# A change to a kernel

A Trainium2 kernel in raw Bass. Each change is traced through the code before it is run; then its result is given, and at the end why.

## The inputs

From the reference program:

~~~python
kernel_name = 'mk_decoder_preln_d1_seqx_r4_d7a339'
~~~

The reference program's inputs, by name, type and shape:

~~~text
x: float32 [8, 256, 512]
ctx_2048: float32 [8, 256, 512]
L0_attn_q_w: float32 [512, 512]
L0_attn_q_b: float32 [512]
L0_attn_k_w: float32 [512, 512]
L0_attn_k_b: float32 [512]
L0_attn_v_w: float32 [512, 512]
L0_attn_v_b: float32 [512]
L0_attn_o_w: float32 [512, 512]
L0_attn_o_b: float32 [512]
L0_xattn_ssm_kernel: float32 [32, 512]
L0_xattn_D: float32 [32]
L0_ffn_gate_weight: float32 [16, 512]
L0_ffn_expert_bias: float32 [16]
L0_ffn_gate_proj: float32 [16, 256, 512]
L0_ffn_up_proj: float32 [16, 256, 512]
L0_ffn_down_proj: float32 [16, 512, 256]
L0_ffn_shared_gate: float32 [256, 512]
L0_ffn_shared_up: float32 [256, 512]
L0_ffn_shared_down: float32 [512, 256]
~~~

## The kernel

This version passes the check below. Parts that the changes do not touch are left out, as marked.

~~~python
from contextlib import ExitStack
import numpy as np
import concourse.bass as bass
from concourse import mybir
F32 = mybir.dt.float32
F32R = mybir.dt.float32r
I32 = mybir.dt.int32
U32 = mybir.dt.uint32
ALU = mybir.AluOpType
ACT = mybir.ActivationFunctionType
AX_X = mybir.AxisListType.X
AX_XY = mybir.AxisListType.XY
P = 128
B, S, D = 8, 256, 512
NT = B * S // P
TPB = S // P
DC = D // P
HEADS, HD = 16, 32
CH, CD = 32, 8
NPAIR = CD * (CD + 1) // 2
GPD = P // HD
NE, I_FF = 16, 256
IC = I_FF // P
TOPK = 4
SLOT_T = 4
SLOT = SLOT_T * P
NSLOT = B * S * TOPK // SLOT + NE - 1
NFULL = B * S * TOPK // SLOT
NROW = NSLOT * SLOT
NCOL = NROW // P
# ... lines 31 to 36 left out
YGAP = 64
def decoder_program(nc, x, ctx2, qwT, kwT, vwT, owT, q_b, k_b, v_b, o_b, ssm, dskip, gateT, ebias,
                    gu_w, dn_w, c_ident, c_block, c_head, c_lt4, c_tri, c_free, c_slotk,
                    c_tok, out):
    with ExitStack() as ctx:
        def sb(name, shape, dt=F32):
            return ctx.enter_context(nc.sbuf_tensor(name, shape, dt))
        def sem(name):
            return ctx.enter_context(nc.semaphore(name))
# ... lines 46 to 51 left out
        PS = ctx.enter_context(nc.psum_tensor("PS", [P, 8, 512], F32))
        X = sb("X", [P, NT, D])
        ident = sb("ident", [P, P])
# ... lines 55 to 58 left out
        qER = sb("qER", [P, 2, DC, S])
# ... lines 60 to 70 left out
        WH = sb1("WH", [P, 4, DC, D], F32R)
        WL = sb1("WL", [P, 4, DC, D], F32R)
# ... lines 73 to 92 left out
        KV = sb1("KV", [P, DC, P + GPD])
# ... lines 94 to 109 left out
        w_hi = sem("w_hi")
        w_lo = sem("w_lo")
# ... lines 112 to 133 left out
        def wait_apart(eng, semaphore, value):
            if eng.engine not in passed:
                passed[eng.engine] = sem(f"passed_{len(passed)}")
            eng.wait_ge(semaphore, value)
            eng.sem_inc(passed[eng.engine], 1)
# ... lines 139 to 143 left out
        def products(pool, i, k):
# ... lines 145 to 149 left out
            nc.gpsimd.tensor_tensor(o[:, :, 0:4 * CD].rearrange("p a (s j) -> p a s j", s=4),
                                    a[:, :, 0:CD].unsqueeze(2).broadcast_to([P, LB, 4, CD]), shifted,
                                    ALU.mult).then_inc(prod_done[k], 1)
            nc.gpsimd.tensor_tensor(o[:, :, 4 * CD:], a[:, :, 0:4], a[:, :, 4:8], ALU.mult).then_inc(prod_done[k], 1)
# ... lines 154 to 157 left out
        def convolve(pe, i, k, chunks=range(DC)):
# ... lines 159 to 161 left out
            for c in chunks:
                for m in range(c + 1):
                    mm = pe.matmul(PS[:, DC * k + c].rearrange("p (b n) -> p b n", n=YGAP)[:, :, 0:NPAIR],
                                   Tz[k][:, (c - m) * P:(c - m + 1) * P], prod[k][:, m], start=(m == 0), stop=(m == c))
                mm.then_inc(conv_ps[k], 1)
        @block_.sync
        def _(sp):
# ... lines 169 to 173 left out
            sp.dma_start(ident[:], c_ident).then_inc(x_in[0], 16)
# ... lines 175 to 205 left out
        def rstd(pool, ln, b):
            wait_apart(pool, mvs[ln], TPB * (b + 1))
            nc.gpsimd.tensor_scalar(ve[ln][:], mv[ln][:, :, 1], LN_EPS, None, ALU.add).then_inc(ves[ln], 1)
# ... lines 209 to 211 left out
        def _(pool):
# ... lines 213 to 217 left out
            pool.wait_ge(w_hi, 2)
            nc.gpsimd.tensor_tensor(WL[:, 1], wstage[:, 1], WH[:, 1].bitcast(F32), ALU.subtract).then_inc(ko_lo, 1)
            rstd(pool, 0, 1)
            pool.wait_ge(w_hi, 4)
            nc.gpsimd.tensor_tensor(WL[:, 3], wstage[:, 3], WH[:, 3].bitcast(F32), ALU.subtract).then_inc(ko_lo, 1)
            pool.wait_ge(ssm_in, 32)
            nc.gpsimd.tensor_tensor(kpad[:, P - 1:P], kpad[:, P - 1:P], dsk[:], ALU.add).then_inc(kpad_done, 1)
# ... lines 225 to 235 left out
        def _(act):
            def split_hi(i):
                act.wait_ge(w_in[i], 16)
                act.activation(WH[:, i], wstage[:, i], ACT.Copy).then_inc(w_hi, 1)
# ... lines 240 to 289 left out
        def _(dve):
# ... lines 291 to 300 left out
            def ln_norm(ln, b):
                dve.wait_ge(rss[ln], b + 1)
                dve.wait_ge(trs[ln], TPB * b)
                for t in range(TPB):
                    dve.tensor_scalar(xn[ln][:, t], X[:, TPB * b + t], mv[ln][:, t, 0:1], rs[ln][:, t:t + 1],
                                      ALU.subtract, ALU.mult).then_inc(xns[ln], 1)
            def x_lo(b):
                for t in range(TPB):
                    dve.wait_ge(xT_hi, TPB * b + t + 1)
                    dve.tensor_tensor(xTl[:, :, t * P:(t + 1) * P], PS[:, 6 + t].rearrange("p (c n) -> p c n", c=DC),
                                      xTh[:, :, t * P:(t + 1) * P].bitcast(F32), ALU.subtract).then_inc(xT_lo, 1)
            def qp(b):
                dve.wait_ge(q_act, (DC + 1) * (b + 1))
                dve.tensor_tensor(qpT[:], qE[:], qR[:], ALU.add).then_inc(qp_done, 1)
            def k_bias(b):
                for t in range(TPB):
                    dve.wait_ge(k_ps, TPB * b + t + 1)
                    dve.tensor_tensor(kt[:, t], PS[:, t], kb[:], ALU.add).then_inc(kt_done, 1)
# ... lines 319 to 321 left out
            def k_phi(b):
                for t in range(TPB):
                    dve.wait_ge(k_act, TPB * b + t + 1)
                    dve.scalar_tensor_tensor(out=kp[:, t], in0=kt[:, t], scalar=0.0, in1=kE[:, t], op0=ALU.max,
                                             op1=ALU.add).then_inc(kp_done, 1)
            def v_bias(b):
                for t in range(TPB):
                    dve.wait_ge(v_ps, TPB * b + t + 1)
                    dve.tensor_tensor(v1[:, t, :, 0:P], PS[:, 2 + t].rearrange("p (c n) -> p c n", c=DC),
                                      vb[:].rearrange("p (c n) -> p c n", c=DC), ALU.add).then_inc(v_done, 1)
            def kv_mask(b):
                dve.wait_ge(kv_ps, b + 1)
                for h in range(2):
                    ps = PS[:, 4 + h, 0:2 * (P + 1)].rearrange("p (c n) -> p c n", c=2)
                    dve.tensor_tensor(KV[:, 2 * h:2 * h + 2, 0:P], ps[:, :, 0:P],
                                      block[:].unsqueeze(1).broadcast_to([P, 2, P]), ALU.mult).then_inc(kv_done, 1)
                    dve.tensor_tensor(KV[:, 2 * h:2 * h + 2, P:], ps[:, :, P:P + 1].broadcast_to([P, 2, GPD]),
                                      headm[:].unsqueeze(1).broadcast_to([P, 2, GPD]), ALU.mult).then_inc(kv_done, 1)
            def att_norm(b):
                dve.wait_ge(att_ps, TPB * (b + 1))
                dve.tensor_scalar(dn[:].rearrange("p (k c h) -> p k c h", k=2 * TPB, c=2),
                                  PS[:, 0:2 * TPB, 0:2 * (P + GPD)].rearrange("p k (c n) -> p k c n", c=2)[:, :, :, P:],
                                  ATT_EPS, None, ALU.add).then_inc(dn_done, 1)
# ... lines 345 to 347 left out
                for k in range(2 * TPB):
                    half = at[:].rearrange("p t (k n) -> p (t k) n", k=2)[:, k]
                    dve.tensor_tensor(half.rearrange("p (c h n) -> p c h n", c=2, n=HD),
# ... lines 351 to 353 left out
                                      .broadcast_to([P, 2, GPD, HD]), ALU.mult).then_inc(at_done, 1)
            def a_lo(b):
                for t in range(TPB):
                    dve.wait_ge(aT_hi, TPB * b + t + 1)
                    dve.tensor_tensor(aTl[:, :, t * P:(t + 1) * P], PS[:, 6 + t].rearrange("p (c n) -> p c n", c=DC),
                                      aTh[:, :, t * P:(t + 1) * P].bitcast(F32), ALU.subtract).then_inc(aT_lo, 1)
            def x_add(b):
                for t in range(TPB):
                    dve.wait_ge(o_ps, TPB * b + t + 1)
                    dve.tensor_tensor(xo[:, t], PS[:, 6 + t], ob[:], ALU.add).then_inc(xo_done, 1)
                for t in range(TPB):
                    dve.wait_ge(xo_done, TPB * b + t + 1)
                    dve.tensor_tensor(X[:, TPB * b + t], X[:, TPB * b + t], xo[:, t], ALU.add).then_inc(x1_done, 1)
# ... lines 367 to 391 left out
            def w_lo_part(i):
                dve.wait_ge(w_hi, i + 1)
                dve.tensor_tensor(WL[:, i], wstage[:, i], WH[:, i].bitcast(F32), ALU.subtract).then_inc(w_lo, 1)
# ... lines 395 to 397 left out
            dve.tensor_scalar(nqb[:], qb[:], -1.0, None, ALU.mult).then_inc(nqb_done, 1)
# ... lines 399 to 410 left out
        def _(pe):
# ... lines 412 to 421 left out
            def qproj(b):
# ... lines 423 to 425 left out
                for c in range(DC):
                    o = PS[:, 4 + c // 2, (c % 2) * S:(c % 2 + 1) * S]
                    for hc in range(DC):
                        w = (0, hc, slice(c * P, (c + 1) * P))
                        mm = three_pass(pe, o, WH[(slice(None),) + w], WL[(slice(None),) + w], xTh[:, hc], xTl[:, hc],
                                        hc == 0, hc == DC - 1)
                    mm.then_inc(q_ps, 1)
            def token_proj(i, srch, srcl, bank, done):
                for t in range(TPB):
                    for c in range(DC):
                        ts = slice(t * P, (t + 1) * P)
                        mm = three_pass(pe, PS[:, bank + t], srch[:, c, ts], srcl[:, c, ts], WH[:, i, c], WL[:, i, c],
                                        c == 0, c == DC - 1)
                    mm.then_inc(done, 1)
# ... lines 440 to 451 left out
            def kv(b):
# ... lines 453 to 455 left out
                for c in range(DC):
                    o = PS[:, 4 + c // 2, (c % 2) * (P + 1):(c % 2 + 1) * (P + 1)]
                    for t in range(TPB):
                        mm = pe.matmul(o, kp[:, t, c * P:(c + 1) * P], v1[:, t, c], start=(t == 0), stop=(t == TPB - 1))
                mm.then_inc(kv_ps, 1)
            def att(b):
                pe.wait_ge(kv_done, 4 * (b + 1))
                pe.wait_ge(qp_done, b + 1)
                for t in range(TPB):
                    for c in range(DC):
                        o = PS[:, 2 * t + c // 2, (c % 2) * (P + GPD):(c % 2 + 1) * (P + GPD)]
                        mm = pe.matmul(o, qpT[:, c, t * P:(t + 1) * P], KV[:, c], start=True, stop=True)
                    mm.then_inc(att_ps, 1)
            def t2(b):
                pe.wait_ge(xns[1], TPB * (b + 1))
                pe.wait_ge(xo_done, TPB * (b + 1))
                pe.wait_ge(xT_lo, TPB * (b + 3) if not isinstance(b, int) else TPB * min(b + 3, B))
                transpose_tiles(xn[1], 6, trs[1])
            def step(b, first=False, last=False):
# ... lines 475 to 482 left out
                pe.wait_ge(w_lo, 2)
# ... lines 484 to 493 left out
            pe.wait_ge(w_hi, 1)
            pe.wait_ge(w_lo, 1)
# ... lines 496 to 543 left out
        with nc.Block() as block_:
# ... lines 545 to 572 left out
            def _(pool):
# ... lines 574 to 583 left out
                nc.gpsimd.tensor_tensor(gw_hl[:, :, 1], gw[:], gw_hl[:, :, 0].bitcast(F32), ALU.subtract).then_inc(fixed_lo, 1)
# ... lines 585 to 611 left out
            def _(dve):
                def shifted_by(ap, offset, dims):
                    return bass.AP(tensor=ap.tensor, offset=ap.offset + offset, ap=[ap.ap[0], ap.ap[1]] + dims)
                def terms_ahead(i, k):
# ... lines 616 to 621 left out
                    dve.tensor_tensor(t[:, :, :, :, 0], y[:, :, 0:4 * CD].rearrange("p a (s j) -> p a s j", s=4),
                                      shifted_by(q, 0, [[1, 4], [1, CD]]), ALU.mult).then_inc(y_read[k], 1)
                    half = y[:, :, 4 * CD:NPAIR]
                    dve.tensor_tensor(t[:, :, 3, :, 1].rearrange("p a (t j) -> p a t j", t=2),
                                      half.unsqueeze(2).broadcast_to([P, LB, 2, 4]),
                                      q[:, :, 4:12].rearrange("p a (t j) -> p a t j", t=2), ALU.mult).then_inc(y_read[k], 1)
                def terms_behind(i, k):
                    y, q = Y[k][:].rearrange("p a s n -> p a (s n)"), Q2[k][:]
                    t = term[k][:].rearrange("p s a j u -> p a s j u")
                    dve.tensor_tensor(t[:, :, 0:3, :, 1], shifted_by(y, WRAP - 1, [[YROW - 1, 3], [1, CD]]),
                                      shifted_by(q, CD - 1, [[-1, 3], [1, CD]]), ALU.mult).then_inc(term_behind, 1)
                def reduce(i, k):
                    dve.wait_ge(y_read[k], 2 * (i + 1))
                    wait_apart(dve, term_behind, 2 * i + k + 1)
                    dve.tensor_reduce(QYh[:, :, bass.ds((2 * i + k) * CD, CD)], term[k][:].rearrange("p s a j u -> p a j s u"),
                                      AX_XY, ALU.add).then_inc(reduced, 1)
# ... lines 638 to 654 left out
        NG = NT // SLOT_T
        NX = 3
# ... lines 657 to 662 left out
        def xT(g, low):
            return in_halves(xT01, QYr, g, low)
        def y_shared(g):
            return in_halves(y01, QY, g, 0)
        xTh5, xTl5 = xT(0, 1), xT(1, 1)
# ... lines 668 to 671 left out
        sg5 = [sb(f"sg5{c}", [P, SLOT]) for c in range(IC)]
        hh5 = [sb(f"hh5{c}", [P, SLOT]) for c in range(IC)]
        hTh5 = sb("hTh5", [P, IC, SLOT], F32R)
        hTl5 = sb("hTl5", [P, IC, SLOT], F32R)
# ... lines 676 to 682 left out
        table_row = sb("table_row", [P, 1])
        eb = sb("eb", [P, NE])
        lt4 = sb("lt4", [P, 4, 4])
        tri = sb("tri", [P, P])
# ... lines 687 to 693 stand in the diff
        MB = sb("MB", [P, NT, NE])
        g_hi, g_lo = sb("g_hi", [P, NT * 4, 2]), sb("g_lo", [P, NT * 4, 2])
        g_a, g_b, g_c, GS = (sb(n, [P, NT * 4]) for n in ("g_a", "g_b", "g_c", "GS"))
        g_gt, g_eq = sb("g_gt", [P, NT, 4, 4]), sb("g_eq", [P, NT, 4, 4])
        V8 = sb("V8", [P, NT, 8])
        I8 = sb("I8", [P, NT, 8], U32)
# ... lines 700 to 715 stand in the diff
        LOW, HIF, TOKV = (sb(n, [P, NT, TOPK]) for n in ("LOW", "HIF", "TOKV"))
        LAST = sb("LAST", [P, 1], I32)
        SLE = xn3[2][:, 0:NSLOT * NE].rearrange("p (s e) -> p s e", e=NE)
        ESF = sb("ESF", [P, NSLOT])
        IDX = sb("IDX", [P, NCOL], U32)
        WPOS = sb("WPOS", [P, NCOL])
        ES = sb("ES", [P, NSLOT], I32)
        MORE = sb("MORE", [P, 1], I32)
        HOT = 2
        lowhot = [Tzr[k][:].rearrange("p (r n) -> p r n", r=TOPK) for k in range(HOT)]
        colhot = [C2r[k][:].rearrange("p a j -> p (a j)")[:, 0:TOPK * NCOL]
                  .rearrange("p (r n) -> p r n", r=TOPK) for k in range(HOT)]
        r_in, es_done = sem("r_in"), sem("es_done")
# ... lines 729 to 733 left out
        lg_done, score_done, chain = sem("lg_done"), sem("score_done"), sem("route_step")
        sel_done, we_done, count_ps = sem("sel_done"), sem("we_done"), sem("count_ps")
        low_hot, col_hot, hot_used, idx_ready = sem("low_hot"), sem("col_hot"), sem("hot_used"), sem("idx_ready")
        w_in5 = [sem("gate_up0_in"), sem("gate_up1_in"), sem("down_in")]
        w_hi5, w_lo5 = sem("expert_hi"), sem("expert_lo")
        idx_done, idy_done, xg_in, add_out = sem("idx_done"), sem("idy_done"), sem("xg_in"), sem("add_out")
        xT_ps5, xT_hi5, xT_lo5 = sem("xT_ps5"), sem("xT_hi5"), sem("xT_lo5")
# ... lines 741 to 746 stand in the diff
        def bank_chunks(bank):
            return PS[:, bank].rearrange("p (c n) -> p c n", c=DC)
        def tile_columns(i):
            return slice((i % SLOT_T) * P, (i % SLOT_T + 1) * P)
        def expert_part(w, part):
            return gu_part(w, part) if part < IC else w[:, DC:].rearrange("p c n -> p (c n)")
# ... lines 753 to 756 left out
        with nc.Block() as block_:
            @block_.sync
            def _(sp):
                sp.dma_start(eb[:], bass.AP(tensor=ebias.tensor, offset=0, ap=[[0, P], [1, NE]])).then_inc(r_in, 16)
                for dst, src in ((lt4, c_lt4), (tri, c_tri), (free, c_free), (slotk, c_slotk), (tok, c_tok)):
                    sp.dma_start(dst[:], src).then_inc(r_in, 16)
# ... lines 763 to 766 left out
                sp.dma_start(xs_d[0:B * S].rearrange("(t p) n -> p t n", p=P)[:, :, D:], WE[:]).then_inc(we_out, 16)
# ... lines 768 to 798 left out
                store_group(NG - 1)
# ... lines 800 to 808 left out
            def _(pool):
                def rstd3(i):
                    k = i % 4
                    wait_apart(pool, mv3s, i + 1)
                    nc.gpsimd.tensor_scalar(ve3[k][:], mv3[k][:, 1:2], LN_EPS, None, ALU.add).then_inc(ve3s, 1)
                    pool.wait_ge(ve3s, i + 1)
                    nc.gpsimd.tensor_tensor(rs3[k][:], ve3[k][:], nhalf[:, 0:1], ALU.pow).then_inc(rs3s, 1)
# ... lines 816 to 822 stand in the diff
                    nc.gpsimd.tensor_tensor(hTl5[:, c], hh5[c][:], hTh5[:, c].bitcast(F32), ALU.subtract).then_inc(h_lo5, 1)
                def gathers(s, first=False):
                    if not first:
                        wait_apart(pool, xT_ps5, DC * s)
# ... lines 827 to 833 left out
                def weights(s):
                    wait_apart(pool, xg_in, 16 * SLOT_T * (s + 1))
                    e = expert_of(pool, s)
                    nc.gpsimd.tensor_copy(WPOS[:, bass.ds(SLOT_T * s, SLOT_T)].unsqueeze(2), xg[:, :, bass.ds(e + D, 1)]
                                          ).then_inc(wpos_done, 1)
                def scatters(s, first=False):
# ... lines 840 to 843 left out
                    for t in range(SLOT_T):
                        wait_apart(pool, yo_done, SLOT_T * (s + NG) + t + 1)
                        nc.gpsimd.indirect_dma_start(out=out, out_offset=bass.IndirectOffsetOnAxis(ap=idy[:, t:t + 1], axis=0),
                                                     in_=yo[:, t], in_offset=None, compute_op=ALU.add).then_inc(add_out, 16)
                def body(s):
# ... lines 849 to 871 stand in the diff
                weights(1)
                gathers(2)
                wait_apart(pool, x3_out, 16 * NT)
                scatters(0, first=True)
                with pool.Fori(2, NFULL - 1) as s:
                    body(s)
                with pool.Fori(NFULL - 1, NSLOT - 1) as s:
                    with pool.If(s < last):
                        body(s)
# ... lines 881 to 885 left out
            def _(act):
                def norm(i):
                    k = i % 4
                    if i >= NX:
                        act.wait_ge(xs_out[i % NX], 16 * (i // NX))
                        act.wait_ge(t4_ps, i - NX + 1)
                    wait_apart(act, nb3s, i + 1)
                    act.activation(xn3[i % NX], X[:, i], ACT.Identity, scale=rs3[k][:], bias=nb3[k][:]).then_inc(xn3_done, 1)
                def x3_hi(i):
# ... lines 895 to 908 stand in the diff
                    act.activation(y_shared(g)[:, t], PS[:, 6 + t % 2], ACT.Copy).then_inc(yo_done, 1)
                def w_hi(s, part):
                    wait_apart(act, w_in5[part], 16 * (s + 1))
                    act.activation(expert_part(wh, part), expert_part(ws, part), ACT.Copy).then_inc(w_hi5, 1)
# ... lines 913 to 915 left out
                def y_out(s, t, first=False):
# ... lines 917 to 919 left out
                    act.wait_ge(y_ps5, SLOT_T * (s + NG) + t + 1)
                    act.activation(yo[:, t], PS[:, 6 + t % 2], ACT.Copy, scale=WPOS[:, bass.ds(SLOT_T * s + t, 1)]
                                   ).then_inc(yo_done, 1)
                def next_parts(s, final=False):
                    hid_hi(s + NG, 0)
                    w_hi(s, 2)
                    if not final:
                        w_hi(s + 1, 0)
                        for d in range(DC):
                            x_hi(s + 1, d)
                def body(s, final=False):
                    second = isinstance(s, int) and s == 1
                    silu(s - 1 + NG, 1)
                    hid_hi(s - 1 + NG, 1)
                    w_hi(s, 1)
                    silu(s + NG, 0)
                    for t in range(SLOT_T):
                        y_out(s - 1, t, second)
# ... lines 938 to 971 stand in the diff
                    body(s)
                with act.Fori(NFULL - 1, NSLOT - 1) as s:
                    with act.If(s < last):
                        body(s)
                body(last, final=True)
                silu(last + NG, 1)
                hid_hi(last + NG, 1)
# ... lines 979 to 981 left out
            def _(pe):
                def t3(i):
                    if i >= 2:
                        pe.wait_ge(x2_done, i - 1)
                    for c in range(DC):
                        mm = pe.transpose(PS[:, 4 + i % 2, c * P:(c + 1) * P], QY[:, c, i // TPB, (i % TPB) * P:(i % TPB + 1) * P],
                                          ident[:])
                    mm.then_inc(t3_ps, 1)
                def t4(i):
                    pe.wait_ge(xn3_done, i + 1)
                    if i >= 2:
                        pe.wait_ge(xT_lo, i - 1)
                    for c in range(DC):
                        mm = pe.transpose(PS[:, 6 + i % 2, c * P:(c + 1) * P], xn3[i % NX][:, c * P:(c + 1) * P], ident[:])
                    mm.then_inc(t4_ps, 1)
                def router(i):
                    pe.wait_ge(xT_lo, i + 1)
                    o = PS[:, 3, 2 * NE * i:2 * NE * (i + 1)]
                    for c in range(DC):
                        both = gw_hl[:, c].rearrange("p a e -> p (a e)")
                        pe.matmul(o, xT(i // SLOT_T, 0)[:, c, tile_columns(i)], both, start=(c == 0), stop=False)
                        mm = pe.matmul(o, xT(i // SLOT_T, 1)[:, c, tile_columns(i)], both, start=False, stop=(c == DC - 1))
                    mm.then_inc(rt_ps, 1)
                def gate_up5(n, c, d, xh, xl):
                    for m in range(2):
                        col = slice(m * P, (m + 1) * P)
                        mm = three_pass(pe, PS[:, 2 * c + m], gu_block(wh, c, d)[:, col], gu_block(wl, c, d)[:, col],
                                        xh[:, d], xl[:, d], d == 0, d == DC - 1)
                    if d == DC - 1:
                        mm.then_inc(gu_ps5, 1)
                def down5(n, t, first=False):
                    if t == 0:
                        pe.wait_ge(h_lo5, IC * (n + 1))
                    if not (first and t < 2):
                        pe.wait_ge(yo_done, SLOT_T * n + t - 1)
                    tok_ = slice(t * P, (t + 1) * P)
                    for c in range(IC):
                        mm = three_pass(pe, PS[:, 6 + t % 2], hTh5[:, c, tok_], hTl5[:, c, tok_], wh[:, DC + c], wl[:, DC + c],
                                        c == 0, c == IC - 1)
                    mm.then_inc(y_ps5, 1)
                def place(t):
                    p = t % HOT
                    pe.wait_ge(low_hot, t + 1)
                    pe.wait_ge(col_hot, TOPK * (t + 1))
                    for r in range(TOPK):
# ... lines 1027 to 1039 stand in the diff
                    for t in range(SLOT_T):
                        down5(g, t, first=(g == 0))
                        if placing is not None:
                            place(placing + t)
                def x_transposed(s, d):
                    if d == 0:
                        pe.wait_ge(xg_in, 16 * SLOT_T * (s + 1))
                    if not (isinstance(s, int) and s == 0 and d < 2):
                        pe.wait_ge(xT_lo5, DC * s + d - 1)
                    for t in range(SLOT_T):
                        mm = pe.transpose(PS[:, 4 + d % 2, t * P:(t + 1) * P], xg[:, t, d * P:(d + 1) * P], ident[:])
                    mm.then_inc(xT_ps5, 1)
                def slot_gate_up(s, c, d):
                    if d == 0:
                        pe.wait_ge(w_lo5, NPART * s + c + 1)
                        pe.wait_ge(hh_done5, IC * (s + NG) + c - 1)
                    if c == 0:
                        pe.wait_ge(xT_lo5, DC * s + d + 1)
                    gate_up5(s + NG, c, d, xTh5, xTl5)
                def body(s, final=False):
                    for d in range(DC):
# ... lines 1061 to 1068 stand in the diff
                            x_transposed(s + 1, d)
# ... lines 1070 to 1098 stand in the diff
                pe.wait_ge(es_done, 2)
                last = last_slot(pe)
                body(0)
                body(1)
                with pe.Fori(2, NFULL - 1) as s:
                    body(s)
                with pe.Fori(NFULL - 1, NSLOT - 1) as s:
                    with pe.If(s < last):
                        body(s)
                body(last, final=True)
                pe.wait_ge(w_lo5, NPART * (last + 1))
                for t in range(SLOT_T):
                    down5(last + NG, t)
            @block_.vector
            def _(dve):
                def x2(i):
                    dve.wait_ge(t3_ps, i + 1)
                    dve.tensor_tensor(X[:, i], X[:, i], PS[:, 4 + i % 2], ALU.add).then_inc(x2_done, 1)
# ... lines 1117 to 1122 left out
                def x3_lo(i):
                    dve.wait_ge(xT_hi, i + 1)
                    dve.tensor_tensor(xT(i // SLOT_T, 1)[:, :, tile_columns(i)], bank_chunks(6 + i % 2),
                                      xT(i // SLOT_T, 0)[:, :, tile_columns(i)].bitcast(F32), ALU.subtract).then_inc(xT_lo, 1)
# ... lines 1127 to 1133 left out
                def link(ins):
                    steps[0] += 1
                    ins.then_inc(chain, 1)
                    dve.wait_ge(chain, steps[0])
                def post(ins):
                    steps[0] += 1
                    ins.then_inc(chain, 1)
                def tt(o, a, b, op):
                    link(dve.tensor_tensor(o, a, b, op))
                def tt_post(o, a, b, op):
                    post(dve.tensor_tensor(o, a, b, op))
                def reduce(o, a):
                    link(dve.tensor_reduce(o, a, AX_X, ALU.add))
                dve.wait_ge(rt_ps, NT)
                dve.tensor_reduce(LG[:], PS[:, 3].rearrange("p (t a e) -> p t e a", t=NT, a=2), AX_X, ALU.add).then_inc(lg_done, 1)
                dve.wait_ge(r_in, 16 * 6)
# ... lines 1150 to 1164 left out
                tt(g_eq[:].rearrange("p t g h -> p t (g h)"), g_eq[:].rearrange("p t g h -> p t (g h)"),
                   lt4[:].rearrange("p g h -> p (g h)").unsqueeze(1).broadcast_to([P, NT, 16]), ALU.mult)
                tt(g_gt[:], g_gt[:], g_eq[:], ALU.add)
                reduce(g_a[:], g_gt[:].rearrange("p t g h -> p (t g) h"))
                link(dve.tensor_scalar(g_b[:], g_a[:], 1.5, None, ALU.is_lt))
                link(dve.tensor_scalar(g_c[:], g_b[:], BIG, -BIG, ALU.mult, ALU.add))
                mquad = MB[:].rearrange("p t (g k) -> p (t g) k", k=4)
                tt(mquad, quad, g_b[:].unsqueeze(2).broadcast_to([P, NT * 4, 4]), ALU.mult)
                tt(mquad, mquad, g_c[:].unsqueeze(2).broadcast_to([P, NT * 4, 4]), ALU.add)
# ... lines 1174 to 1179 left out
                    dve.max_index(I8[:, t], V8[:, t], MB[:, t]).then_inc(chain, 1)
                dve.wait_ge(chain, steps[0])
                link(dve.tensor_copy(EF[:], I8[:, :, 0:TOPK]))
                tt(OH.rearrange("p t r e -> p (t r) e"), EF[:].rearrange("p t r -> p (t r)").unsqueeze(2).broadcast_to([P, NT * TOPK, NE]),
# ... lines 1184 to 1220 stand in the diff
                post(dve.tensor_scalar(HII[:], DI[:], 7, None, ALU.arith_shift_right))
                link(dve.tensor_scalar(LOWI[:], DI[:], SLOT - 1, None, ALU.bitwise_and))
                post(dve.tensor_copy(HIF[:], HII[:]))
                link(dve.tensor_copy(LOW[:], LOWI[:]))
                tt_post(TOKV[:], tok[:, 0:NT].unsqueeze(2).broadcast_to([P, NT, TOPK]), LOW[:], ALU.subtract)
                link(dve.tensor_scalar(LOWI[:], DI[:], P - 1, None, ALU.bitwise_and))
                link(dve.tensor_copy(LOW[:], LOWI[:]))
                def one_hots(t):
# ... lines 1229 to 1239 stand in the diff
                   free[:, 0:NSLOT].unsqueeze(2).broadcast_to([P, NSLOT, NE]), ALU.is_le)
                reduce(ESF[:], SLE)
                dve.tensor_scalar(ES[:], ESF[:], float(NE - 1), None, ALU.min).then_inc(es_done, 1)
                link(dve.tensor_scalar(LAST[:], ends[:, NE - 1:NE], -1.0, None, ALU.add))
                dve.tensor_scalar(MORE[:], LAST[:], -float(NFULL - 1), None, ALU.add).then_inc(es_done, 1)
# ... lines 1245 to 1247 left out
                dve.tensor_tensor(IDX[:].rearrange("p (s t) -> p s t", t=SLOT_T), PS[:, 5, 0:NCOL].rearrange("p (s t) -> p s t", t=SLOT_T),
                                  tok[:, NT:].unsqueeze(1).broadcast_to([P, NSLOT, SLOT_T]), ALU.add).then_inc(idx_ready, 1)
                def w_lo(s, part):
                    dve.wait_ge(w_hi5, NPART * s + part + 1)
                    dve.tensor_tensor(expert_part(wl, part), expert_part(ws, part), expert_part(wh, part).bitcast(F32),
                                      ALU.subtract).then_inc(w_lo5, 1)
                def x_lo(s, d):
                    dve.wait_ge(xT_hi5, DC * s + d + 1)
                    dve.tensor_tensor(xTl5[:, d], PS[:, 4 + d % 2], xTh5[:, d].bitcast(F32), ALU.subtract).then_inc(xT_lo5, 1)
                def hidden(s, c):
                    wait_apart(dve, h_lo5, IC * (s + NG) + c - 1)
                    dve.wait_ge(silu5, IC * (s + NG) + c + 1)
                    dve.tensor_tensor(hh5[c][:], PS[:, 2 * c + 1], sg5[c][:], ALU.mult).then_inc(hh_done5, 1)
                def hid_lo(s, c):
                    dve.wait_ge(h_hi5, IC * (s + NG) + c + 1)
                    dve.tensor_tensor(hTl5[:, c], hh5[c][:], hTh5[:, c].bitcast(F32), ALU.subtract).then_inc(h_lo5, 1)
                def add_shared(g):
# ... lines 1265 to 1275 stand in the diff
                    w_lo(s, 2)
                    if not final:
                        w_lo(s + 1, 0)
                        for d in range(DC):
                            x_lo(s + 1, d)
# ... lines 1281 to 1299 stand in the diff
                    with dve.If(s < last):
                        body(s)
                body(last, final=True)
                hidden(last, 1)
                hid_lo(last, 1)
# ... lines 1305 to 1307 left out
def lay_out(x, ctx_2048, L0_attn_q_w, L0_attn_q_b, L0_attn_k_w, L0_attn_k_b, L0_attn_v_w, L0_attn_v_b,
# ... lines 1309 to 1317 left out
    gu = np.stack([g, u], axis=1).reshape(NE + 1, 2, IC, P, DC, P).transpose(0, 5, 2, 4, 1, 3)
# ... lines 1319 to 1327 left out
        np.eye(P, dtype=np.float32),
# ... lines 1329 to 1351 left out
~~~

## The check

Each version is built for the chip and then run in the instruction-level simulator with its race detector on. The run must end, and the outputs must be finite and agree with the reference within bounds. A version can fail by a data race, a semaphore race, a deadlock, NaN or inf, wrong values, a read of memory that it has not written, or a refusal by the build. The simulator fills memory that was never written with NaN and refuses most reads of bytes that still belong to an earlier tile.

## Change 1, to the kernel above

~~~diff
--- before.py
+++ after.py
@@ -687,7 +687,8 @@
         free = sb("free", [P, P])
         slotk = sb("slotk", [P, B * S // SLOT])
         tok = sb("tok", [P, NT + SLOT_T])
-        ones = sb("ones", [P, P])
+        tri_r, ones_r = sb("tri_r", [P, P], F32R), sb("ones_r", [P, P], F32R)
+        lower = sb("lower", [P, NE, NE])
         LG = sb("LG", [P, NT, NE])
         SC = sb("SC", [P, NT, NE])
         BI = sb("BI", [P, NT, NE])
@@ -700,16 +701,15 @@
         EF = sb("EF", [P, NT, TOPK])
         OH = qER[:, 1].rearrange("p c s -> p (c s)").rearrange("p (t r e) -> p t r e", t=NT, r=TOPK)
         OT = xn3_all[:, 0:2].rearrange("p k n -> p (k n)").rearrange("p (t r e) -> p t r e", t=NT, r=TOPK)
-        SEL = sb("SEL", [P, NT, NE])
+        SELr = sb("SEL", [P, NT + 1, NE], F32R)
+        SEL = SELr[:, 0:NT].bitcast(F32)
         SM = sb("SM", [P, NT, NE])
         WE = sb("WE", [P, NT, NE])
         dsum, drec = sb("dsum", [P, NT]), sb("drec", [P, NT])
-        TOT = sb("TOT", [P, NT, NE])
-        acc = [qER[:, 0, 2 * k].rearrange("p (t e) -> p t e", t=NT) for k in range(2)]
         NSK = sb("NSK", [P, NE, B * S // SLOT])
         NS = sb("NS", [P, NE])
-        se = [sb(f"se{k}", [P, NE]) for k in range(2)]
-        base = sb("base", [P, NE])
+        before = qER[:, 0, 0].rearrange("p (e f) -> p e f", e=NE)
+        base, ends = sb("base", [P, NE]), sb("ends", [P, NE])
         POS = sb("POS", [P, NT, NE])
         DEST = sb("DEST", [P, NT, TOPK])
         DI, LOWI, HII = (sb(n, [P, NT, TOPK], I32) for n in ("DI", "LOWI", "HII"))
@@ -741,6 +741,11 @@
         gu_ps5, silu5, up5, hh_done5 = sem("gu_ps5"), sem("silu5"), sem("up5"), sem("hh_done5")
         h_hi5, h_lo5, y_ps5, yo_done, wpos_done = sem("h_hi5"), sem("h_lo5"), sem("y_ps5"), sem("yo_done"), sem("wpos_done")
         NPART = IC + 1
+        halves = [(0, 0), (1, 0), (0, 1), (1, 1)] + [(g, c) for g in range(2, NG) for c in range(IC)]
+        free_ready = sem("free_ready")
+        free_ps = PS[:, 4, 3 * P:4 * P]
+        def turn(n, c):
+            return halves.index((n, c)) if isinstance(n, int) and n < NG else IC * n + c
         def all_rows_out(eng):
             for k in range(NX):
                 wait_apart(eng, xs_out[k], 16 * len(range(k, NT, NX)))
@@ -816,7 +821,7 @@
                     wait_apart(pool, rs3s, i + 1)
                     nc.gpsimd.tensor_scalar(nb3[k][:], mv3[k][:, 0:1], rs3[k][:], -1.0, ALU.mult, ALU.mult).then_inc(nb3s, 1)
                 def hidden(g, c):
-                    wait_apart(pool, up5, IC * g + c + 1)
+                    wait_apart(pool, up5, turn(g, c) + 1)
                     nc.gpsimd.tensor_tensor(hh5[c][:], hh5[c][:], sg5[c][:], ALU.mult).then_inc(hh_done5, 1)
                 def hid_lo(g, c):
                     wait_apart(pool, h_hi5, IC * g + c + 1)
@@ -849,23 +854,31 @@
                     weights(s)
                     gathers(s + 1)
                     scatters(s - 1)
-                nc.gpsimd.memset(ones[:], 1.0).then_inc(memsets, 1)
+                nc.gpsimd.memset(ones_r[:].bitcast(I32), 0x3F800000).then_inc(memsets, 1)
+                nc.gpsimd.memset(SELr[:, NT].bitcast(I32), 0).then_inc(memsets, 1)
+                wait_apart(pool, r_in, 16 * 6)
+                nc.gpsimd.tensor_copy(tri_r[:], tri[:]).then_inc(memsets, 1)
                 for i in range(NT):
                     rstd3(i)
-                for g in range(NG - 1):
-                    for c in range(IC):
-                        hidden(g, c)
-                        hid_lo(g, c)
-                hidden(NG - 1, 0)
+                hidden(0, 0)
+                hid_lo(0, 0)
+                hidden(1, 0)
+                hidden(0, 1)
+                hid_lo(0, 1)
+                hid_lo(1, 0)
+                hidden(1, 1)
+                hid_lo(1, 1)
+                for c in range(IC):
+                    hidden(2, c)
+                    hid_lo(2, c)
+                hidden(3, 0)
+                hid_lo(3, 0)
                 wait_apart(pool, idx_ready, 1)
                 all_rows_out(pool)
                 wait_apart(pool, we_out, 16)
                 wait_apart(pool, zero_out, 32 * SLOT_T)
                 wait_apart(pool, es_done, 2)
                 gathers(0, first=True)
-                hid_lo(NG - 1, 0)
-                hidden(NG - 1, 1)
-                hid_lo(NG - 1, 1)
                 last = last_slot(pool)
                 weights(0)
                 gathers(1)
@@ -895,14 +908,14 @@
                     act.wait_ge(t4_ps, i + 1)
                     act.activation(xT(i // SLOT_T, 0)[:, :, tile_columns(i)], bank_chunks(6 + i % 2), ACT.Copy).then_inc(xT_hi, 1)
                 def silu(n, c):
-                    act.wait_ge(gu_ps5, IC * n + c + 1)
+                    act.wait_ge(gu_ps5, turn(n, c) + 1)
                     act.activation(sg5[c][:], PS[:, 2 * c], ACT.Silu).then_inc(silu5, 1)
                 def up(g, c):
                     if g > 0:
                         wait_apart(act, h_lo5, IC * (g - 1) + c + 1)
                     act.activation(hh5[c][:], PS[:, 2 * c + 1], ACT.Copy).then_inc(up5, 1)
                 def hid_hi(n, c):
-                    act.wait_ge(hh_done5, IC * n + c + 1)
+                    act.wait_ge(hh_done5, turn(n, c) + 1)
                     act.activation(hTh5[:, c], hh5[c][:], ACT.Copy).then_inc(h_hi5, 1)
                 def y_shared_out(g, t):
                     act.wait_ge(y_ps5, SLOT_T * g + t + 1)
@@ -938,34 +951,49 @@
                     next_parts(s, final)
                 act.activation(table_row[:], ident[:, 0:1], ACT.Sigmoid)
                 for i in range(NT):
-                    norm(i)
                     if i > 0:
                         x3_hi(i - 1)
+                    norm(i)
+                    if i == 2 * SLOT_T + 1:
+                        silu(0, 0)
+                        up(0, 0)
+                act.activation(table_row[:], ident[:, 0:1], ACT.Sigmoid)
                 x3_hi(NT - 1)
                 act.wait_ge(lg_done, 1)
                 act.activation(SC[:], LG[:], ACT.Sigmoid).then_inc(score_done, 1)
-                for g in range(NG):
-                    silu(g, 0)
-                    up(g, 0)
-                    if g > 0:
-                        for t in range(SLOT_T):
-                            y_shared_out(g - 1, t)
-                    if g == NG - 1:
-                        w_hi(0, 0)
-                    hid_hi(g, 0)
-                    silu(g, 1)
-                    up(g, 1)
-                    if g < NG - 1:
-                        hid_hi(g, 1)
+                def shared_out(g):
+                    for t in range(SLOT_T):
+                        y_shared_out(g, t)
+                hid_hi(0, 0)
+                silu(1, 0)
+                up(1, 0)
+                silu(0, 1)
+                up(0, 1)
+                hid_hi(0, 1)
+                shared_out(0)
+                hid_hi(1, 0)
+                silu(1, 1)
+                up(1, 1)
+                hid_hi(1, 1)
+                shared_out(1)
+                for c in range(IC):
+                    silu(2, c)
+                    up(2, c)
+                    hid_hi(2, c)
+                silu(3, 0)
+                up(3, 0)
+                shared_out(2)
+                w_hi(0, 0)
+                hid_hi(3, 0)
+                silu(3, 1)
+                hid_hi(3, 1)
+                w_hi(0, 1)
+                shared_out(3)
                 for d in range(DC):
                     x_hi(0, d)
-                hid_hi(NG - 1, 1)
                 act.wait_ge(es_done, 2)
                 last = last_slot(act)
-                w_hi(0, 1)
                 silu(NG, 0)
-                for t in range(SLOT_T):
-                    y_shared_out(NG - 1, t)
                 next_parts(0)
                 body(1)
                 with act.Fori(2, NFULL - 1) as s:
@@ -1027,13 +1055,13 @@
                         mm = pe.matmul(PS[:, 5, 0:NCOL], lowhot[p][:, r], colhot[p][:, r],
                                        start=(t == 0 and r == 0), stop=(t == NT - 1 and r == TOPK - 1))
                     mm.then_inc(hot_used, 1)
+                def shared_step(g, c, d):
+                    if g > 0 and d == 0:
+                        pe.wait_ge(up5, turn(g - 1, c) + 1)
+                    gate_up5(g, c, d, xT(g, 0), xT(g, 1))
                 def shared_gate_up(g, c, placing=None):
-                    if g == 0 and c == 1:
-                        pe.wait_ge(lg_done, 1)
-                    if g > 0:
-                        pe.wait_ge(hh_done5, IC * g + c - 1)
                     for d in range(DC):
-                        gate_up5(g, c, d, xT(g, 0), xT(g, 1))
+                        shared_step(g, c, d)
                         if placing is not None:
                             place(placing + d)
                 def shared_down(g, placing=None):
@@ -1061,8 +1089,8 @@
                         slot_gate_up(s, 0, d)
                     if not (isinstance(s, int) and s == 0):
                         pe.wait_ge(w_lo5, NPART * s)
-                    for t in range(SLOT_T):
-                        down5(s - 1 + NG, t)
+                        for t in range(SLOT_T):
+                            down5(s - 1 + NG, t)
                     for d in range(DC):
                         slot_gate_up(s, 1, d)
                         if not final:
@@ -1070,29 +1098,39 @@
                 t3(0)
                 t3(1)
                 for i in range(NT):
-                    t4(i)
                     if i + 2 < NT:
                         t3(i + 2)
+                    if 0 <= i - SLOT_T - 1 < DC:
+                        shared_step(0, 0, i - SLOT_T - 1)
+                    if 0 <= i - 2 * SLOT_T - 2 < DC:
+                        shared_step(1, 0, i - 2 * SLOT_T - 2)
+                    t4(i)
                     if i > 0:
                         router(i - 1)
                 router(NT - 1)
-                shared_gate_up(0, 0)
+                pe.wait_ge(r_in, 16 * 6)
+                pe.matmul(free_ps, ident[:], free[:], start=True, stop=True).then_inc(free_ready, 1)
+                pe.wait_ge(lg_done, 1)
                 shared_gate_up(0, 1)
-                shared_gate_up(1, 0)
+                shared_down(0)
+                shared_step(1, 1, 0)
+                shared_step(1, 1, 1)
                 pe.wait_ge(sel_done, 1)
-                pe.wait_ge(r_in, 16 * 6)
-                pe.wait_ge(memsets, 5)
-                sel = SEL[:].rearrange("p t e -> p (t e)")
-                pe.matmul(PS[:, 4, 0:NT * NE], tri[:], sel, start=True, stop=True)
-                pe.matmul(PS[:, 4, NT * NE:], ones[:], sel, start=True, stop=True).then_inc(count_ps, 1)
-                shared_down(0)
-                shared_gate_up(1, 1)
+                pe.wait_ge(memsets, 7)
+                pe.matmul(PS[:, 4, 0:(NT + 1) * NE], tri_r[:], SELr[:].rearrange("p t e -> p (t e)"), start=True, stop=False)
+                for t in range(NT):
+                    mm = pe.matmul(PS[:, 4, (t + 1) * NE:(NT + 1) * NE].rearrange("p (t e) -> p t e", e=NE), ones_r[:],
+                                   SELr[:, t].unsqueeze(1).broadcast_to([P, NT - t, NE]), start=False, stop=(t == NT - 1))
+                mm.then_inc(count_ps, 1)
+                shared_step(1, 1, 2)
+                shared_step(1, 1, 3)
+                shared_down(1)
                 shared_gate_up(2, 0, placing=0)
-                shared_down(1, placing=SLOT_T)
-                shared_gate_up(2, 1, placing=2 * SLOT_T)
-                shared_gate_up(3, 0, placing=3 * SLOT_T)
-                shared_down(2)
+                shared_gate_up(2, 1, placing=SLOT_T)
+                shared_gate_up(3, 0, placing=2 * SLOT_T)
+                shared_down(2, placing=3 * SLOT_T)
                 shared_gate_up(3, 1)
+                shared_down(3)
                 pe.wait_ge(idx_ready, 1)
                 for d in range(DC):
                     x_transposed(0, d)
@@ -1184,37 +1222,25 @@
                    free[:, 0:NE].unsqueeze(1).broadcast_to([P, NT * TOPK, NE]), ALU.is_equal)
                 all_rows_out(dve)
                 tt(OT[:, :, 0:2], OH[:, :, 0:2], OH[:, :, 2:4], ALU.add)
-                dve.tensor_tensor(SEL[:], OT[:, :, 0], OT[:, :, 1], ALU.add).then_inc(sel_done, 1)
+                dve.tensor_tensor(SELr[:, 0:NT], OT[:, :, 0], OT[:, :, 1], ALU.add).then_inc(sel_done, 1)
                 dve.wait_ge(sel_done, 1)
-                tt(SM[:], SC[:], SEL[:], ALU.mult)
+                tt(SM[:], SC[:], SEL, ALU.mult)
                 reduce(dsum[:], SM[:])
                 link(dve.tensor_scalar(dsum[:], dsum[:], 1e-20, None, ALU.add))
                 link(dve.reciprocal(drec[:], dsum[:]))
                 dve.scalar_tensor_tensor(out=WE[:], in0=SM[:], scalar=2.5, in1=drec[:].unsqueeze(2).broadcast_to([P, NT, NE]),
                                          op0=ALU.mult, op1=ALU.mult).then_inc(we_done, 1)
+                link(dve.tensor_scalar(lower[:], free[:, 0:NE].unsqueeze(1).broadcast_to([P, NE, NE]), 0.0, None, ALU.add))
+                tt(lower[:], free[:, 0:NE].unsqueeze(2).broadcast_to([P, NE, NE]), lower[:], ALU.is_gt)
                 dve.wait_ge(count_ps, 1)
-                link(dve.tensor_copy(TOT[:].rearrange("p t e -> p (t e)"), PS[:, 4, NT * NE:]))
-                cur, k, n = TOT, 1, 0
-                while k < NT:
-                    nxt = acc[n % 2]
-                    post(dve.tensor_copy(nxt[:, 0:k], cur[:, 0:k]))
-                    tt(nxt[:, k:], cur[:, k:], cur[:, 0:NT - k], ALU.add)
-                    cur, k, n = nxt, 2 * k, n + 1
-                tt(NSK[:], cur[:, NT - 1].unsqueeze(2).broadcast_to([P, NE, B * S // SLOT]),
+                tt(NSK[:], PS[:, 4, NT * NE:(NT + 1) * NE].unsqueeze(2).broadcast_to([P, NE, B * S // SLOT]),
                    slotk[:].unsqueeze(1).broadcast_to([P, NE, B * S // SLOT]), ALU.is_gt)
                 reduce(NS[:], NSK[:])
-                tt_post(POS[:], cur[:], TOT[:], ALU.subtract)
-                cur, k, n = NS, 1, 0
-                while k < NE:
-                    nxt = se[n % 2]
-                    post(dve.tensor_copy(nxt[:, 0:k], cur[:, 0:k]))
-                    tt(nxt[:, k:], cur[:, k:], cur[:, 0:NE - k], ALU.add)
-                    cur, k, n = nxt, 2 * k, n + 1
-                ends = cur
-                tt(base[:], ends[:], NS[:], ALU.subtract)
-                link(dve.tensor_scalar(base[:], base[:], float(SLOT), None, ALU.mult))
-                tt(POS[:], POS[:], base[:].unsqueeze(1).broadcast_to([P, NT, NE]), ALU.add)
-                tt(POS[:].rearrange("p t e -> p (t e)"), POS[:].rearrange("p t e -> p (t e)"), PS[:, 4, 0:NT * NE], ALU.add)
+                tt(before, lower[:], NS[:].unsqueeze(1).broadcast_to([P, NE, NE]), ALU.mult)
+                reduce(base[:], before)
+                post(dve.tensor_tensor(ends[:], base[:], NS[:], ALU.add))
+                link(dve.scalar_tensor_tensor(out=POS[:], in0=base[:].unsqueeze(1).broadcast_to([P, NT, NE]), scalar=float(SLOT),
+                                              in1=PS[:, 4, 0:NT * NE].rearrange("p (t e) -> p t e", t=NT), op0=ALU.mult, op1=ALU.add))
                 tt(OT, OH, POS[:].unsqueeze(2).broadcast_to([P, NT, TOPK, NE]), ALU.mult)
                 reduce(DEST[:], OT)
                 link(dve.tensor_copy(DI[:], DEST[:]))
@@ -1229,11 +1255,12 @@
                     p = t % HOT
                     if t >= HOT:
                         wait_apart(dve, hot_used, t - HOT + 1)
-                    dve.tensor_tensor(lowhot[p], free[:].unsqueeze(1).broadcast_to([P, TOPK, P]),
+                    dve.tensor_tensor(lowhot[p], free_ps.unsqueeze(1).broadcast_to([P, TOPK, P]),
                                       LOW[:, t].unsqueeze(2).broadcast_to([P, TOPK, P]), ALU.is_equal).then_inc(low_hot, 1)
                     for r in range(TOPK):
-                        dve.tensor_scalar(colhot[p][:, r], free[:, 0:NCOL], HIF[:, t, r:r + 1], TOKV[:, t, r:r + 1],
+                        dve.tensor_scalar(colhot[p][:, r], free_ps[:, 0:NCOL], HIF[:, t, r:r + 1], TOKV[:, t, r:r + 1],
                                           ALU.is_equal, ALU.mult).then_inc(col_hot, 1)
+                dve.wait_ge(free_ready, 1)
                 one_hots(0)
                 one_hots(1)
                 tt(SLE, ends[:].unsqueeze(1).broadcast_to([P, NSLOT, NE]),
@@ -1265,11 +1292,9 @@
                     for t in range(SLOT_T):
                         wait_apart(dve, yo_done, SLOT_T * g + t + 1)
                         dve.tensor_tensor(X[:, SLOT_T * g + t], X[:, SLOT_T * g + t], y_shared(g)[:, t], ALU.add).then_inc(x3_done, 1)
-                def body(s, final=False, added=None):
+                def body(s, final=False):
                     hidden(s - 1, 1)
                     hid_lo(s - 1, 1)
-                    if added is not None:
-                        add_shared(added)
                     w_lo(s, 1)
                     hidden(s, 0)
                     hid_lo(s, 0)
@@ -1281,19 +1306,22 @@
                 add_shared(0)
                 add_shared(1)
                 w_lo(0, 0)
+                hidden(-1, 1)
+                hid_lo(-1, 1)
+                w_lo(0, 1)
                 add_shared(2)
                 for d in range(DC):
                     x_lo(0, d)
                 dve.wait_ge(es_done, 2)
                 last = last_slot(dve)
-                w_lo(0, 1)
+                add_shared(3)
                 hidden(0, 0)
                 hid_lo(0, 0)
                 w_lo(0, 2)
                 w_lo(1, 0)
                 for d in range(DC):
                     x_lo(1, d)
-                body(1, added=NG - 1)
+                body(1)
                 with dve.Fori(2, NFULL - 1) as s:
                     body(s)
                 with dve.Fori(NFULL - 1, NSLOT - 1) as s:
~~~

### Trace

1. Hunks in order.
 - Buffers: `ones` becomes `tri_r`, `ones_r` (F32R). `lower` is new. `SELr` has NT+1 tiles, with `SEL` a bitcast view. `TOT`, `acc`, `se` go; `before` lies on `qER[:, 0, 0]`; `ends` is its own tensor.
 - `halves`, `turn`, `free_ready`, and `free_ps` = bank 4, columns 384..511.
 - Pool: `hidden` waits by `turn`; three `memsets` increments; new order of shared halves, the last half (3,1) removed.
 - Act: `silu` and `hid_hi` wait by `turn`; `x3_hi(i-1)` before `norm(i)`; new shared order.
 - PE: `shared_step`, waits on `up5`; `body(0)` loses its down products; gate/up steps inside the t3/t4 loop; counts accumulated in bank 4; places moved.
 - DVE: prefix sums by matmul and `lower`; one-hots read `free_ps`; DVE does half (3,1); `add_shared(3)` is earlier.

2. Act/PE loop. Can `x3_hi(i-1)` ahead of `norm(i)` block? It needs t4(i-1), which needs xn3_done ≥ i, given by norm(i-1). t4(i) needs xT_lo ≥ i-1, from x3_hi(i-2), issued in trip i-1. `t3(i + 2)` now precedes t4(i) and needs x2_done ≥ i+1. The DVE loop order is left out, but the old act order (norm(i) before x3_hi(i-1)) forced x2(i) before x3_lo(i-1), so x2(i) cannot depend on t4(i). No cycle.

3. Early steps. `shared_step(0,0,d)` runs at i=5..8. Router(3), at i=4, waited xT_lo ≥ 4, so tiles 0..3 are ready. `shared_step(1,0,d)` runs at i=10..13; router(8) at i=9 waited 9 ≥ 8. Its wait up5 ≥ 1 comes from act `up(0, 0)` after norm(9), whose needs are t3(9) (PE trip 7), t4(8) and gu_ps5 1 (trip 8), all before trip 10. Banks are 0 and 1; routers use 3, t4 uses 6/7, t3 uses 4/5. The gate/up steps write banks 2/3 only after `pe.wait_ge(lg_done, 1)`. This also covers the removed lg_done line.

4. Do the counts agree with issue order? PE finishes (0,0),(1,0),(0,1),(1,1),(2,0),(2,1),(3,0),(3,1), exactly `halves`. Act silu and up follow it; up5 ends at 7. Pool hh_done5: 1..7 in the same order, DVE makes 8. h_hi5 on act goes (0,0),(0,1),(1,0),(1,1)..., matching IC*g+c+1. h_lo5 on pool goes the same way up to 7, and DVE `hid_lo(-1, 1)` makes 8.
 Bank reuse: (1,1) waits up5 3, (2,0) 2, (2,1) 4, (3,0) 5, (3,1) 6; each is the up copy of the former user. slot_gate_up(0,0) waits hh_done5 7, (0,1) waits 8, which is DVE's read of bank 3.

5. Two engines now increment h_lo5 unordered near 7/8: pool `hid_lo(3, 0)` waits h_hi5 7, and DVE's waits h_hi5 8. Can a wait for 7 be met by the wrong one? DVE `hidden(0, 0)` waits h_lo5 ≥ 7 to protect hh5[0]. Before it stands `add_shared(3)`, waiting yo_done 16, from act's shared_out(3), from down5(3,·), which waited h_lo5 ≥ 8. Both increments are in by then. For hh_done5, act waits 7 in hid_hi(3,0) before silu(3,1), and DVE's increment needs silu5 8, so 7 can only be the pool's.

6. Shared buffers. sg5[0] is rewritten by silu(1,0) after hid_hi(0,0) saw hh_done5 1; sg5[1] by silu(1,1) after 3; by silu(3,1) after 6. hh5: up(1,0) waits h_lo5 1, up(1,1) 2, up(2,0) 3, up(2,1) 4, up(3,0) 5, DVE hidden(-1,1) 6. hTh5: hid_hi(1,0) follows shared_out(0), hid_hi(2,0) follows shared_out(1), hid_hi(3,0) follows shared_out(2), each implying the down products ended.
 wh part 0 is overwritten after shared_out(2), and shared_down(2) follows shared_gate_up(3,0). Part 1 follows silu(3,1), part 2 follows shared_out(3).

7. Deadlock in the middle. Pool `hid_lo(1, 0)` needs h_hi5 3, after shared_out(0), which needs down(0), which needs h_lo5 2, already given by (0,0),(0,1). PE down5(0,2) needs yo_done 1; act is then in shared_out(0). sel_done depends on DVE, SC and all_rows_out, none on PE's later code. Places run 0..3, 4..7, 8..11, 12..15; DVE needs only hot_used. Act w_hi(0,0) needs the expert load after es_done; es_done follows one_hots(0) and (1) and needs count_ps, issued earlier. `body(0)` on PE skips down because shared_down(3) ran, so y_ps5 stays 16 before slot 0.
 DVE's w_lo(0,1) now precedes add_shared(2), and needs the DMA of part 1. If the sync queue stored group 2 first this would hang; those lines are left out.

8. Bank 4. `free_ps` is written after router(15), so x2(14) has read the bank. The count matmul with start=True clears bits of the bank, not data; the Trainium skill's PSUM page says only bits are cleared. Columns 0..271 and 384..511 are disjoint. Later matmuls with start=False add where the tri product set the bits. For t=0 the output is tiles 1..16, for t=15 tile 16 only; each size is (16-t)*16, matching. Column block 16 gets zeros from tri plus all tile sums: the totals. DVE reads bank 4 only after count_ps; PE next writes it in x_transposed(0,0), after idx_ready. During one-hots PE writes banks 0..3, 5, 6, 7: no collision.

9. memsets: one increment became three, 5 → 7. r_in: eb plus five, 96. tri_r, ones_r and SELr[:, NT] are all written before the wait of 7. 0x3F800000 is 127·2^23, exact in fp32. Whether the builder accepts memsets through an I32 view as F32R matmul inputs, the Trainium skill does not say.

10. Values. lower[e,f] = (e > f); before = lower·NS[f]; base = exclusive sum of slots; ends = base+NS. POS = base·512 + (within-tile + earlier tiles), equal to the old sum. `before` is 256 wide, 16·16. OH sits in qER[:, 1], apart. Each link waits the running chain count, the `post` of ends included. Each DVE instruction has one PSUM tensor input at most; pointer scalars are SBUF.

11. shared_down(0) now precedes sel_done, so y_shared(0) is written earlier. Where `y01` lives is left out; printed lines show no routing buffer under it. Space grows about 0.5 KiB.

12. Nothing printed fails. The riskiest access is DVE's write of hh5[0] in hidden(0,0), closed by `wait_apart(dve, yo_done, SLOT_T * g + t + 1)` in add_shared(3). Left open are the sync queue order, the place of y01 and whether the builder accepts memsets through an I32 view as F32R matmul inputs. The forecast is a pass.

Verdict before the run: it passes the check (chance of passing: 76 in 100).

### Result

The version passed the check. It also gave the right result on a Trainium2 chip.

## Why change 1 passed

A near version failed with a data race:

~~~text
PsumBankConflict: PSUM bank conflict (core 0): PE WRITE(PS) and the earlier DVE READ(PS) both use PSUM bank 5, partitions 0-31, and nothing orders them: the earlier instruction is DVE instruction #594 and engine PE is only synchronized with DVE instructions through #589.
[cut]
~~~

From that version to this one:

~~~diff
--- before.py
+++ after.py
@@ -744,5 +744,5 @@
         halves = [(0, 0), (1, 0), (0, 1), (1, 1)] + [(g, c) for g in range(2, NG) for c in range(IC)]
         free_ready = sem("free_ready")
-        free_ps = PS[:, 5, P:2 * P]
+        free_ps = PS[:, 4, 3 * P:4 * P]
         def turn(n, c):
             return halves.index((n, c)) if isinstance(n, int) and n < NG else IC * n + c
~~~

`one_hots(t)` on DVE now reads PSUM. Its `is_equal` operations take `free_ps`, while PE runs `place` for the preceding tile.

`place(t)` waits only for `low_hot` at t+1 and `col_hot` at `TOPK * (t + 1)`. It is therefore ordered behind the five DVE instructions of `one_hots(t)`, not those of t+1. It accumulates into `PS[:, 5, 0:NCOL]`.

With `free_ps = PS[:, 5, P:2 * P]` both engines use bank 5. NCOL is 124, so no column is shared, but the bank is. The message says PE's write is synchronised only through DVE #589, while #594 reads. The gap of five likely makes these the last instructions of `one_hots(0)` and `one_hots(1)`.

The message and the Trainium skill's PSUM page give the same rule: two engines on one bank and quadrant, with nothing that orders them, can collide, by the page even at disjoint columns.

`free_ps = PS[:, 4, 3 * P:4 * P]` keeps this right. Bank 4 gets the free row, then the counts in columns 0..271. DVE passes `dve.wait_ge(count_ps, 1)` before reading either. PE next writes bank 4 in `x_transposed(0, d)`, after `pe.wait_ge(idx_ready, 1)`; DVE raises `idx_ready` after its one-hot reads. The count's `start=True` clears bits, not data, so the free row survives.

The trace in hindsight. The forecast was right. Step 8 decided it: disjoint columns in bank 4, DVE behind `count_ps`, PE's next write behind `idx_ready`, and PE in banks 0..3, 5, 6 and 7 during the one-hots. Step 12 named `hh5[0]` as the riskiest access; step 5 closes it, but the near version broke at the place closed in step 8. The sync queue order (step 7), the place of `y01` (step 11) and the I32 memsets feeding F32R operands (step 9) rested on left-out lines or unknown builder behaviour. The pass settles them for the build and simulator, and the right result on the chip agrees.

To carry over. When a vector operand moves from SBUF into PSUM, list every access to PSUM by another engine that may run during its reads, matmuls and ScalarE's alike, and compare banks, not columns. A semaphore that orders tile t does not cover the reads for tile t+1.
